# Reordered kernel head (adjacency split, score pipeline, load order) and the last batch's division moved to another engine

A Trainium2 kernel in raw Bass, reviewed for correctness before it was run.

## The reference

~~~python
import numpy as np
import jax
import jax.numpy as jnp
def _softmax(x, axis=-1):
    return jax.nn.softmax(x, axis=axis)
def _gelu(x):
    return jax.nn.gelu(x, approximate=True)
def _silu(x):
    return jax.nn.silu(x)
def _sigmoid(x):
    return jax.nn.sigmoid(x)
def _layernorm(x, axis=-1, eps=1e-05):
    m = jnp.mean(x, axis=axis, keepdims=True)
    v = jnp.var(x, axis=axis, keepdims=True)
    return (x - m) / jnp.sqrt(v + eps)
def _scatter_add(tgt, idx, src, axis=0):
    return tgt.at[idx].add(src)
def _segment_sum(src, seg, n):
    return jax.ops.segment_sum(src, seg, n)
kernel_name = 'mk_adj_resnorm_d1_adj_r2_9a4d7a'
def setup_inputs(seed: int=0):
    np.random.seed(seed)
    _w = jnp.asarray
    def _rec_inputs():
        import jax
        import jax.numpy as jnp
        _gk = jax.random.key(seed)
        x = -0.0005207 + 1.001 * jax.random.normal(jax.random.fold_in(_gk, 1), (8, 1024, 64), jnp.float32)
        _a = jax.random.bernoulli(jax.random.fold_in(_gk, 2), 0.0078125, (1024, 1024))
        _a = jnp.logical_or(_a, jnp.swapaxes(_a, -1, -2))
        _a = jnp.logical_or(_a, jnp.eye(1024, dtype=bool))
        _af = _a.astype(jnp.float32)
        _af = _af * jax.random.uniform(jax.random.fold_in(_gk, 3), (1024, 1024), jnp.float32, 0.05, 1)
        adj = _af
        return (x, adj)
    x, adj = _rec_inputs()
    def _L0_gnn_setup():
        import jax, jax.numpy as jnp
        import numpy as np
        B, N, C_IN, C_OUT = (16, 1024, 64, 64)
        key = jax.random.key(seed)
        ks = jax.random.split(key, 7)
        scale = 1.0 / np.sqrt(C_IN)
        return {'x': jax.random.normal(ks[0], (B, N, C_IN), dtype=jnp.float32), 'adj': jax.random.uniform(ks[1], (N, N), dtype=jnp.float32), 'Wq': jax.random.normal(ks[2], (C_OUT, C_IN), dtype=jnp.float32) * scale, 'bq': jax.random.normal(ks[3], (C_OUT,), dtype=jnp.float32) * scale, 'Wk': jax.random.normal(ks[4], (C_OUT, C_IN), dtype=jnp.float32) * scale, 'bk': jax.random.normal(ks[5], (C_OUT,), dtype=jnp.float32) * scale, 'Wv': jax.random.normal(ks[6], (C_OUT, C_IN), dtype=jnp.float32) * scale}
    _L0_gnn_all = _L0_gnn_setup()
    _L0_gnn_in = {k: v for k, v in _L0_gnn_all.items() if k in ('Wq', 'bq', 'Wk', 'bk', 'Wv')}
    del _L0_gnn_all
    return {'x': x, 'adj': adj, 'L0_gnn_Wq': _L0_gnn_in['Wq'], 'L0_gnn_bq': _L0_gnn_in['bq'], 'L0_gnn_Wk': _L0_gnn_in['Wk'], 'L0_gnn_bk': _L0_gnn_in['bk'], 'L0_gnn_Wv': _L0_gnn_in['Wv']}
def reference(x, adj, L0_gnn_Wq, L0_gnn_bq, L0_gnn_Wk, L0_gnn_bk, L0_gnn_Wv):
    import jax
    import jax.numpy as jnp
    def _L0_gnn_ref(x, adj, Wq, bq, Wk, bk, Wv):
        import jax, jax.numpy as jnp
        import numpy as np
        B, N, C_IN, C_OUT = (16, 1024, 64, 64)
        Q = jnp.einsum('bnc,oc->bno', x, Wq) + bq
        K = jnp.einsum('bnc,oc->bno', x, Wk) + bk
        V = jnp.einsum('bnc,oc->bno', x, Wv)
        score = jnp.einsum('bnc,bmc->bnm', Q, K)
        score = jax.nn.softmax(score, axis=1)
        score = jnp.einsum('bnm,mc->bnc', score, adj)
        out = jnp.einsum('bnm,bmc->bnc', score, V)
        return out
    x = _layernorm(x + _L0_gnn_ref(x, adj, L0_gnn_Wq, L0_gnn_bq, L0_gnn_Wk, L0_gnn_bk, L0_gnn_Wv), axis=-1)
    return x
_drawn_inputs = setup_inputs
def setup_inputs(seed=0):
    import zlib
    import numpy as np
    out = dict(_drawn_inputs(seed))
    spreads = {}
    factors = {}
    for name, (base, spread) in spreads.items():
        noise = np.random.default_rng([zlib.crc32(name.encode()), seed]).standard_normal(out[name].shape)
        drawn = base * np.exp(spread * noise) if base else spread * noise
        out[name] = jnp.asarray(drawn.astype(out[name].dtype))
    for name, factor in factors.items():
        out[name] = (out[name] * factor).astype(out[name].dtype)
    return out
~~~

## The kernel before

This version passed the check below.

~~~python
from contextlib import ExitStack
import concourse.bass as bass
from concourse import mybir
F32 = mybir.dt.float32
F32R = mybir.dt.float32r
ALU = mybir.AluOpType
ACT = mybir.ActivationFunctionType
AX_X = mybir.AxisListType.X
B, N, C = 8, 1024, 64
P = 128
NCH = N // P
BANK = 512
HALVES = N // BANK
STEPS = NCH // 2
EPS = 1e-5
SCORE_BUFS = 2
Y_BANKS = 2
RAW_ADJ = 2
ADJ_BUFS = 2
HEAD = 2
LOOPED = B - HEAD - 2
LAST = B - 1
HALF_K = NCH // HALVES
def bits(ap):
    return ap.bitcast(F32)
def gnn_resnorm_kernel(nc: bass.Bass, xT, xn, adjT, w_all, out):
    ctx = ExitStack()
    with ctx:
        def sb(name, shape, dt=F32):
            return ctx.enter_context(nc.sbuf_tensor(name, shape, dt))
        def pb(name, shape):
            return ctx.enter_context(nc.psum_tensor(name, shape, F32))
        def sem(name):
            return ctx.enter_context(nc.semaphore(name))
        weights = sb("weights", [P, 2 * P + 1])
        w_raw = weights[:, 0:P]
        wv = weights[:, P:2 * P]
        bias = weights[:, 2 * P:2 * P + 1]
        w_high = sb("w_high", [P, P], F32R)
        w_low = sb("w_low", [P, P], F32R)
        x_raw = sb("x_raw", [P, N])
        x_split = sb("x_split", [P, N], F32R)
        q_high = sb("q_high", [P, 2, N], F32R)
        q_low = sb("q_low", [P, 2, N], F32R)
        k_split = sb("k_split", [P, 2, N], F32R)
        x_nodes = sb("x_nodes", [P, NCH, B * C])
        xn_high = sb("xn_high", [P, NCH, B * C], F32R)
        xn_low = sb("xn_low", [P, NCH, B * C], F32R)
        adj_raw = sb("adj_raw", [P, RAW_ADJ, NCH * P])
        adj_high = sb("adj_high", [P, ADJ_BUFS, NCH * P], F32R)
        adj_low = sb("adj_low", [P, ADJ_BUFS, NCH * P], F32R)
        ax = sb("ax", [P, NCH, B * C])
        ax_scaled = sb("ax_scaled", [P, 2, NCH, C])
        probs = sb("probs", [P, 2, NCH, N])
        neg_max = sb("neg_max", [P, 2, NCH])
        sums = sb("sums", [P, 2, NCH])
        recip = sb("recip", [P, 2, NCH])
        agg = sb("agg", [P, N])
        y = sb("y", [P, NCH, C])
        cent = sb("cent", [P, NCH, C])
        normed = sb("normed", [P, NCH, C])
        stats = sb("stats", [P, NCH, 6])
        moments = sb("moments", [P, NCH, 2])
        var_eps = sb("var_eps", [P, NCH])
        rstd = sb("rstd", [P, NCH])
        neg_half = sb("neg_half", [P, NCH])
        start_mark = sb("start_mark", [P, 16])
        scores = [pb(f"scores{i}", [P, N]) for i in range(SCORE_BUFS)]
        acc = pb("acc", [P, N])
        misc = pb("misc", [P, N])
        xn_split = [sem(f"xn_split{i}") for i in range(4)]
        last_aggregated = [sem(f"last_aggregated{i}") for i in range(HALVES)]
        last_copied = [sem(f"last_copied{i}") for i in range(HALVES)]
        last_mixed = [sem(f"last_mixed{i}") for i in range(HALVES)]
        last_added = [sem(f"last_added{i}") for i in range(HALVES)]
        last_stats = [sem(f"last_stats{i}") for i in range(HALVES)]
        last_moments = [sem(f"last_moments{i}") for i in range(HALVES)]
        last_var = [sem(f"last_var{i}") for i in range(HALVES)]
        last_deviation = [sem(f"last_deviation{i}") for i in range(HALVES)]
        last_rstd = [sem(f"last_rstd{i}") for i in range(HALVES)]
        last_centered = [sem(f"last_centered{i}") for i in range(HALVES)]
        last_normalized = [sem(f"last_normalized{i}") for i in range(HALVES)]
        w_landed = sem("w_landed")
        x_landed = sem("x_landed")
        xn_landed = [sem(f"xn_landed{i}") for i in range(4)]
        adj_landed = [sem(f"adj_landed{i}") for i in range(RAW_ADJ)]
        q_doubled = [sem(f"q_doubled{i}") for i in range(2)]
        out_stored = sem("out_stored")
        projected = sem("projected")
        scores_ready = sem("scores_ready")
        ax_ready = sem("ax_ready")
        aggregated = sem("aggregated")
        mixed = sem("mixed")
        w_rounded = sem("w_rounded")
        x_rounded = sem("x_rounded")
        xn_rounded = [sem(f"xn_rounded{i}") for i in range(4)]
        adj_rounded = sem("adj_rounded")
        q_rounded = sem("q_rounded")
        k_rounded = sem("k_rounded")
        exp_done = sem("exp_done")
        agg_copied = sem("agg_copied")
        w_split = sem("w_split")
        q_split = sem("q_split")
        k_split_done = sem("k_split_done")
        max_done = sem("max_done")
        ax_copied = sem("ax_copied")
        recip_done = sem("recip_done")
        residual_added = sem("residual_added")
        stats_done = sem("stats_done")
        moments_done = sem("moments_done")
        var_done = sem("var_done")
        rstd_done = sem("rstd_done")
        constant_set = sem("constant_set")
        x_split_done = sem("x_split_done")
        adj_split = sem("adj_split")
        ax_divided = sem("ax_divided")
        centered = sem("centered")
        normalized = sem("normalized")
        XN_PARTS = len(xn_landed)
        XN_K = NCH // XN_PARTS
        FROM_ONE = (k_split_done, residual_added, agg_copied, scores_ready, mixed, centered,
                    aggregated, normalized, out_stored)
        def after(count):
            return count + 1
        def exp_count(batch, chunks):
            return batch * NCH + (chunks + SCORE_BUFS)
        def ax_count(group):
            return group + (1 + Y_BANKS)
        def half_k(h):
            return slice(h * HALF_K, (h + 1) * HALF_K)
        block = ctx.enter_context(nc.Block())
        @block.sync
        def _(sp):
            def load_x(batch):
                for half in range(2):
                    sp.dma_start(x_raw[half * C:(half + 1) * C, :], xT[batch]).then_inc(x_landed, 16)
            def load_adj(j):
                if j >= RAW_ADJ:
                    sp.wait_ge(adj_split, j - RAW_ADJ + 1)
                sp.dma_start(adj_raw[:, j % RAW_ADJ, :], adjT[j]).then_inc(adj_landed[j % RAW_ADJ], 16)
            load_x(0)
            for part in range(XN_PARTS):
                ks = slice(part * XN_K, (part + 1) * XN_K)
                sp.dma_start(x_nodes[:, ks, :], xn[:, ks, :]).then_inc(xn_landed[part], 16)
            def double_q(batch, par):
                sp.wait_ge(q_rounded, batch * HALVES + HALVES)
                sp.dma_start(bits(q_high[C:P, par, :]), bits(q_high[0:C, par, :])).then_inc(q_doubled[par], 16)
                sp.wait_ge(q_split, batch * HALVES + HALVES)
                sp.dma_start(bits(q_low[C:P, par, :]), bits(q_low[0:C, par, :])).then_inc(q_doubled[par], 16)
            load_adj(0)
            load_adj(1)
            double_q(0, 0)
            sp.wait_ge(x_split_done, 1)
            load_x(1)
            load_adj(2)
            sp.wait_ge(x_split_done, 2)
            load_x(2)
            double_q(1, 1)
            for j in range(3, 6):
                load_adj(j)
            sp.wait_ge(x_split_done, 3)
            load_x(3)
            load_adj(6)
            double_q(2, 0)
            load_adj(7)
            def store(b):
                sp.wait_ge(normalized, after(b + 1))
                sp.dma_start(out[b], normed[:, :, :]).then_inc(out_stored, 16)
            with sp.Fori(0, LOOPED // 2) as i:
                for par in range(2):
                    b = i * 2 + par
                    sp.wait_ge(x_split_done, b + HEAD + 2)
                    load_x(b + HEAD + 2)
                    double_q(b + HEAD + 1, 1 - par)
                    store(b)
            for b in range(LOOPED, LAST):
                if b + HEAD + 1 < B:
                    double_q(b + HEAD + 1, 1 - b % 2)
                store(b)
            for h in range(HALVES):
                sp.wait_ge(last_normalized[h], 1)
                sp.dma_start(out[LAST][:, h * HALF_K * C:(h + 1) * HALF_K * C],
                             normed[:, half_k(h), :]).then_inc(out_stored, 16)
            sp.wait_ge(out_stored, after(16 * (LAST + HALVES)))
        @block.tensor
        def _(pe):
            def project(batch):
                pe.wait_ge(x_split_done, batch + 1)
                pe.wait_ge(k_split_done, after(batch * HALVES))
                for h in range(HALVES):
                    cols = slice(h * BANK, (h + 1) * BANK)
                    nc.tensor.matmul(misc[:, cols], w_high[:, :], x_split[:, cols],
                                     start=True, stop=False)
                    nc.tensor.matmul(misc[:, cols], w_low[:, :], x_split[:, cols],
                                     start=False, stop=True).then_inc(projected, 1)
            def score(batch, par, u):
                if u == 0:
                    pe.wait_ge(q_doubled[par], (batch - par) * 16 + 32)
                    pe.wait_ge(k_split_done, after(batch * HALVES + HALVES))
                for s in range(2):
                    j = 2 * u + s
                    pe.wait_ge(exp_done, exp_count(batch, j + 1 - SCORE_BUFS))
                    for h in range(HALVES):
                        cols = slice(h * BANK, (h + 1) * BANK)
                        keys = k_split[:, par, j * P:(j + 1) * P]
                        nc.tensor.matmul(scores[s][:, cols], keys, q_high[:, par, cols],
                                         start=True, stop=False)
                        last = nc.tensor.matmul(scores[s][:, cols], keys, q_low[:, par, cols],
                                                start=False, stop=True)
                    last.then_inc(scores_ready, 1)
            def adj_times_x(group, u):
                pe.wait_ge(adj_split, group + 1)
                pe.wait_ge(ax_copied, group + 1)
                rows = acc[:, (u % Y_BANKS) * BANK:(u % Y_BANKS + 1) * BANK]
                a, b = adj_high[:, u % ADJ_BUFS, :], adj_low[:, u % ADJ_BUFS, :]
                for k in range(NCH):
                    if group == 0 and k % XN_K == 0:
                        pe.wait_ge(xn_split[k // XN_K], 1)
                    ms = slice(k * P, (k + 1) * P)
                    nc.tensor.matmul(rows, a[:, ms], xn_high[:, k, :], start=(k == 0), stop=False)
                    nc.tensor.matmul(rows, a[:, ms], xn_low[:, k, :], start=False, stop=False)
                    last = nc.tensor.matmul(rows, b[:, ms], xn_high[:, k, :], start=False,
                                            stop=(k == NCH - 1))
                last.then_inc(ax_ready, 1)
            def aggregate(b, par, u, into):
                if u == 0:
                    pe.wait_ge(ax_divided, b + 1)
                    pe.wait_ge(exp_done, exp_count(b, NCH))
                    if into is acc:
                        pe.wait_ge(agg_copied, after(b))
                for h in range(HALVES):
                    for s in range(2):
                        last = nc.tensor.matmul(
                            into[s * C:(s + 1) * C, h * BANK:(h + 1) * BANK],
                            ax_scaled[:, par, 2 * u + s, :],
                            probs[:, par, 2 * u + s, h * BANK:(h + 1) * BANK],
                            start=(u == 0), stop=(u == STEPS - 1))
                    if into is not acc and u == STEPS - 1:
                        last.then_inc(last_aggregated[h], 1)
                if into is acc:
                    last.then_inc(aggregated, 1)
            def mix(ks, done):
                for k in ks:
                    last = nc.tensor.matmul(misc[:, k * P:(k + 1) * P], agg[:, k * P:(k + 1) * P],
                                            wv, start=True, stop=True)
                last.then_inc(done, 1)
            pe.wait_ge(w_split, 1)
            project(0)
            score(0, 0, 0)
            for b in range(HEAD):
                for u in range(STEPS):
                    adj_times_x(b * STEPS + u, u)
                    if u == 0:
                        project(b + 1)
                    ahead = b * STEPS + u + 1
                    if ahead < HEAD * STEPS - 1:
                        score(ahead // STEPS, ahead // STEPS, ahead % STEPS)
            score(HEAD - 1, HEAD - 1, STEPS - 1)
            pe.wait_ge(ax_copied, ax_count(NCH - 1))
            def batch(b, par, scoring, projecting):
                for u in range(STEPS):
                    aggregate(b, par, u, acc)
                    if projecting and u == 0:
                        pe.wait_ge(residual_added, after(b))
                        project(b + HEAD + 1)
                    if scoring:
                        score(b + HEAD, par, u)
                if projecting:
                    pe.wait_ge(k_split_done, after((b + HEAD + 2) * HALVES))
                else:
                    pe.wait_ge(residual_added, after(b))
                pe.wait_ge(agg_copied, after(b + 1))
                mix(range(NCH), mixed)
            with pe.Fori(0, LOOPED // 2) as i:
                for par in range(2):
                    batch(i * 2 + par, par, True, True)
            for b in range(LOOPED, LAST - 1):
                batch(b, b % 2, b + HEAD < B, b + HEAD + 1 < B)
            for u in range(STEPS):
                aggregate(LAST - 1, (LAST - 1) % 2, u, acc)
            for u in range(STEPS):
                aggregate(LAST, LAST % 2, u, scores[0])
                if u == 1:
                    pe.wait_ge(residual_added, after(LAST - 1))
                    pe.wait_ge(agg_copied, after(LAST))
                    mix(range(NCH), mixed)
            pe.wait_ge(residual_added, after(LAST))
            for h in range(HALVES):
                pe.wait_ge(last_copied[h], 1)
                mix(range(h * HALF_K, (h + 1) * HALF_K), last_mixed[h])
        @block.scalar
        def _(act):
            act.dma_start(weights[:, :], w_all).then_inc(w_landed, 16)
            def round_x(batch):
                act.wait_ge(x_landed, batch * 32 + 32)
                if not isinstance(batch, int) or batch > 0:
                    act.wait_ge(projected, batch * HALVES)
                nc.scalar.activation(x_split[:, :], x_raw[:, :], ACT.Copy).then_inc(x_rounded, 1)
            def round_q(batch, par):
                for h in range(HALVES):
                    cols = slice(h * BANK, (h + 1) * BANK)
                    act.wait_ge(projected, batch * HALVES + (h + 1))
                    if not isinstance(batch, int) or batch > 1:
                        act.wait_ge(scores_ready, after((batch - 1) * NCH))
                    nc.scalar.activation(q_high[0:C, par, cols], misc[0:C, cols], ACT.Identity,
                                         bias=bias[0:C, :]).then_inc(q_rounded, 1)
            def round_k(batch, par):
                for h in range(HALVES):
                    cols = slice(h * BANK, (h + 1) * BANK)
                    act.wait_ge(projected, batch * HALVES + (h + 1))
                    nc.scalar.activation(k_split[C:P, par, cols], misc[C:P, cols], ACT.Identity,
                                         bias=bias[C:P, :]).then_inc(k_rounded, 1)
            def round_xn(part):
                act.wait_ge(xn_landed[part], 16)
                ks = slice(part * XN_K, (part + 1) * XN_K)
                nc.scalar.activation(xn_high[:, ks, :], x_nodes[:, ks, :], ACT.Copy).then_inc(xn_rounded[part], 1)
            def round_adj(group):
                act.wait_ge(adj_landed[group % RAW_ADJ], 16 * (group // RAW_ADJ + 1))
                act.wait_ge(ax_copied, group + 1)
                nc.scalar.activation(adj_high[:, group % ADJ_BUFS, :], adj_raw[:, group % RAW_ADJ, :],
                                     ACT.Copy).then_inc(adj_rounded, 1)
            def exps(batch, par, u, aggregating=None):
                if aggregating is not None:
                    act.wait_ge(aggregated, after(aggregating * STEPS + (u + 1)))
                for s in range(2):
                    j = 2 * u + s
                    act.wait_ge(max_done, batch * NCH + (j + 1))
                    nc.scalar.activation(probs[:, par, j, :], scores[s][:, :], ACT.Exp,
                                         bias=neg_max[:, par, j:j + 1],
                                         accum_out=sums[:, par, j:j + 1]).then_inc(exp_done, 1)
            act.wait_ge(w_landed, 16)
            nc.scalar.activation(w_high[:, :], w_raw, ACT.Copy).then_inc(w_rounded, 1)
            round_x(0)
            round_xn(0)
            round_q(0, 0)
            round_k(0, 0)
            round_xn(2)
            round_xn(3)
            round_adj(0)
            exps(0, 0, 0)
            round_adj(1)
            round_x(1)
            for b in range(HEAD):
                for u in range(STEPS):
                    if b * STEPS + u + 2 < NCH:
                        round_adj(b * STEPS + u + 2)
                    if u == 0:
                        round_q(b + 1, (b + 1) % 2)
                    if u == 1:
                        round_k(b + 1, (b + 1) % 2)
                    if u == 2:
                        round_x(b + 2)
                    ahead = b * STEPS + u + 1
                    if ahead < HEAD * STEPS - 1:
                        exps(ahead // STEPS, ahead // STEPS, ahead % STEPS)
            exps(HEAD - 1, HEAD - 1, STEPS - 1)
            def batch(b, par, scoring, projecting, splitting):
                for u in range(STEPS):
                    if u == STEPS - 1:
                        act.wait_ge(aggregated, after(b * STEPS + STEPS))
                        act.wait_ge(mixed, after(b))
                        nc.scalar.activation(agg[:, :], acc[:, :], ACT.Copy).then_inc(agg_copied, 1)
                    if projecting and u == 0:
                        round_q(b + HEAD + 1, 1 - par)
                    if projecting and u == 1:
                        round_k(b + HEAD + 1, 1 - par)
                    if splitting and u == 3:
                        round_x(b + HEAD + 2)
                    if scoring:
                        exps(b + HEAD, par, u, b)
            with act.Fori(0, LOOPED // 2) as i:
                for par in range(2):
                    batch(i * 2 + par, par, True, True, True)
            for b in range(LOOPED, LAST):
                batch(b, b % 2, b + HEAD < B, b + HEAD + 1 < B, b + HEAD + 2 < B)
            act.wait_ge(last_aggregated[0], 1)
            act.wait_ge(mixed, after(LAST))
            nc.scalar.activation(agg[:, 0:BANK], scores[0][:, 0:BANK], ACT.Copy).then_inc(last_copied[0], 1)
            for h in range(HALVES):
                act.wait_ge(last_var[h], 1)
                nc.scalar.activation(rstd[:, half_k(h)], var_eps[:, half_k(h)],
                                     ACT.Sqrt).then_inc(last_deviation[h], 1)
        @block.vector
        def _(dve):
            starts = [exp_done] * SCORE_BUFS + [ax_copied] * Y_BANKS + list(FROM_ONE)
            for n, semaphore in enumerate(starts):
                nc.vector.memset(start_mark[:, n:n + 1], 0.0).then_inc(semaphore, 1)
            def split_q(batch, par):
                for h in range(HALVES):
                    cols = slice(h * BANK, (h + 1) * BANK)
                    dve.wait_ge(q_rounded, batch * HALVES + (h + 1))
                    nc.vector.scalar_tensor_tensor(
                        out=q_low[0:C, par, cols], in0=misc[0:C, cols], scalar=bias[0:C, :],
                        in1=bits(q_high[0:C, par, cols]), op0=ALU.add, op1=ALU.subtract).then_inc(q_split, 1)
            def split_k(batch, par):
                for h in range(HALVES):
                    cols = slice(h * BANK, (h + 1) * BANK)
                    dve.wait_ge(k_rounded, batch * HALVES + (h + 1))
                    nc.vector.scalar_tensor_tensor(
                        out=k_split[0:C, par, cols], in0=misc[C:P, cols], scalar=bias[C:P, :],
                        in1=bits(k_split[C:P, par, cols]), op0=ALU.add, op1=ALU.subtract).then_inc(k_split_done, 1)
            def maxima(batch, par, u):
                for s in range(2):
                    j = 2 * u + s
                    dve.wait_ge(scores_ready, after(batch * NCH + (j + 1)))
                    nc.vector.tensor_reduce(neg_max[:, par, j:j + 1], scores[s][:, :], AX_X, ALU.max,
                                            negate=True).then_inc(max_done, 1)
            def reciprocals(batch, par):
                dve.wait_ge(exp_done, exp_count(batch, NCH))
                nc.vector.reciprocal(recip[:, par, :], sums[:, par, :]).then_inc(recip_done, 1)
            def residual_and_moments(b):
                dve.wait_ge(mixed, after(b + 1))
                dve.wait_ge(centered, after(b))
                nc.vector.tensor_tensor(y[:, :, :], misc[:, :].rearrange("p (k c) -> p k c", k=NCH)[:, :, 0:C],
                                        x_nodes[:, :, bass.ds(b * C, C)], ALU.add).then_inc(residual_added, 1)
                dve.wait_ge(residual_added, after(b + 1))
                for k in range(NCH):
                    last = nc.vector.bn_stats(stats[:, k, :], y[:, k, :])
                last.then_inc(stats_done, 1)
                dve.wait_ge(stats_done, b + 1)
                nc.vector.memset(start_mark[:, 0:1], 0.0)
                for k in range(NCH):
                    last = nc.vector.bn_aggr(moments[:, k, :], stats[:, k, :])
                last.then_inc(moments_done, 1)
                dve.wait_ge(moments_done, b + 1)
                dve.wait_ge(normalized, after(b))
                nc.vector.tensor_scalar(var_eps[:, :], moments[:, :, 1], EPS, None, ALU.add).then_inc(var_done, 1)
            def split_x(batch):
                dve.wait_ge(x_rounded, batch + 1)
                nc.vector.tensor_tensor(x_split[C:P, :], x_raw[C:P, :], bits(x_split[C:P, :]),
                                        ALU.subtract).then_inc(x_split_done, 1)
            def split_xn(part):
                ks = slice(part * XN_K, (part + 1) * XN_K)
                dve.wait_ge(xn_rounded[part], 1)
                nc.vector.tensor_tensor(xn_low[:, ks, :], x_nodes[:, ks, :], bits(xn_high[:, ks, :]),
                                        ALU.subtract).then_inc(xn_split[part], 1)
            dve.wait_ge(w_rounded, 1)
            nc.vector.tensor_tensor(w_low[:, :], w_raw, bits(w_high[:, :]), ALU.subtract).then_inc(w_split, 1)
            split_x(0)
            dve.wait_ge(xn_landed[1], 16)
            ks = slice(XN_K, 2 * XN_K)
            nc.vector.tensor_copy(xn_high[:, ks, :], x_nodes[:, ks, :]).then_inc(xn_rounded[1], 1)
            split_xn(1)
            split_q(0, 0)
            split_k(0, 0)
            split_xn(3)
            maxima(0, 0, 0)
            split_x(1)
            for b in range(HEAD):
                for u in range(STEPS):
                    group = b * STEPS + u
                    dve.wait_ge(ax_ready, group + 1)
                    nc.vector.tensor_copy(ax[:, group, :],
                                          acc[:, (u % Y_BANKS) * BANK:(u % Y_BANKS + 1) * BANK]).then_inc(ax_copied, 1)
                    ahead = group + 1
                    if ahead < HEAD * STEPS - 1:
                        maxima(ahead // STEPS, ahead // STEPS, ahead % STEPS)
                    if ahead == HEAD * STEPS - 1:
                        reciprocals(0, 0)
                    if u == 0:
                        split_q(b + 1, (b + 1) % 2)
                    if u == 1:
                        split_k(b + 1, (b + 1) % 2)
                    if u == 2:
                        split_x(b + 2)
            maxima(HEAD - 1, HEAD - 1, STEPS - 1)
            def batch(b, par, scoring, projecting, following):
                if following:
                    reciprocals(b + 1, 1 - par)
                for u in range(STEPS):
                    if scoring:
                        maxima(b + HEAD, par, u)
                    if projecting and u == 0:
                        split_q(b + HEAD + 1, 1 - par)
                    if projecting and u == 1:
                        split_k(b + HEAD + 1, 1 - par)
                residual_and_moments(b)
            with dve.Fori(0, LOOPED // 2) as i:
                for par in range(2):
                    batch(i * 2 + par, par, True, True, True)
            for b in range(LOOPED, LAST):
                batch(b, b % 2, b + HEAD < B, b + HEAD + 1 < B, b + 1 < B)
            dve.wait_ge(last_aggregated[1], 1)
            dve.wait_ge(mixed, after(LAST))
            nc.vector.tensor_copy(agg[:, BANK:N], scores[0][:, BANK:N]).then_inc(last_copied[1], 1)
            dve.wait_ge(centered, after(LAST))
            for h in range(HALVES):
                ks = half_k(h)
                dve.wait_ge(last_mixed[h], 1)
                nc.vector.tensor_tensor(y[:, ks, :], misc[:, :].rearrange("p (k c) -> p k c", k=NCH)[:, ks, 0:C],
                                        x_nodes[:, ks, LAST * C:B * C], ALU.add).then_inc(last_added[h], 1)
                dve.wait_ge(last_added[h], 1)
                for k in range(h * HALF_K, (h + 1) * HALF_K):
                    last = nc.vector.bn_stats(stats[:, k, :], y[:, k, :])
                last.then_inc(last_stats[h], 1)
                dve.wait_ge(last_stats[h], 1)
                for k in range(h * HALF_K, (h + 1) * HALF_K):
                    last = nc.vector.bn_aggr(moments[:, k, :], stats[:, k, :])
                last.then_inc(last_moments[h], 1)
                dve.wait_ge(last_moments[h], 1)
                dve.wait_ge(normalized, after(LAST))
                nc.vector.tensor_scalar(var_eps[:, ks], moments[:, ks, 1], EPS, None, ALU.add).then_inc(last_var[h], 1)
            dve.wait_ge(out_stored, after(16 * LAST))
            for h in range(HALVES):
                ks = half_k(h)
                dve.wait_ge(last_deviation[h], 1)
                nc.vector.reciprocal(recip[:, 0, ks], rstd[:, ks]).then_inc(last_rstd[h], 1)
                dve.wait_ge(last_rstd[h], 1)
                dve.wait_ge(last_centered[h], 1)
                nc.vector.tensor_tensor(normed[:, ks, :], cent[:, ks, :],
                                        recip[:, 0, ks].unsqueeze(2).broadcast_to([P, HALF_K, C]),
                                        ALU.mult).then_inc(last_normalized[h], 1)
        @block.gpsimd
        def _(pool):
            def split_x(batch):
                pool.wait_ge(x_rounded, batch + 1)
                nc.gpsimd.tensor_tensor(x_split[C:P, :], x_raw[C:P, :], bits(x_split[C:P, :]),
                                        ALU.subtract).then_inc(x_split_done, 1)
                pool.wait_ge(x_split_done, batch + 1)
            def divide_ax(b, par):
                pool.wait_ge(recip_done, b + 1)
                nc.gpsimd.tensor_tensor(ax_scaled[:, par, :, :], ax[:, :, bass.ds(b * C, C)],
                                        recip[:, par, :].unsqueeze(2).broadcast_to([P, NCH, C]),
                                        ALU.mult).then_inc(ax_divided, 1)
            def center(b):
                pool.wait_ge(moments_done, b + 1)
                pool.wait_ge(normalized, after(b))
                nc.gpsimd.tensor_tensor(cent[:, :, :], y[:, :, :],
                                        moments[:, :, 0:1].broadcast_to([P, NCH, C]),
                                        ALU.subtract).then_inc(centered, 1)
            def normalize(b):
                pool.wait_ge(var_done, b + 1)
                nc.gpsimd.tensor_tensor(rstd[:, :], var_eps[:, :], neg_half[:, :], ALU.pow).then_inc(rstd_done, 1)
                pool.wait_ge(rstd_done, b + 1)
                pool.wait_ge(centered, after(b + 1))
                pool.wait_ge(out_stored, after(b * 16))
                nc.gpsimd.tensor_tensor(normed[:, :, :], cent[:, :, :],
                                        rstd[:, :].unsqueeze(2).broadcast_to([P, NCH, C]),
                                        ALU.mult).then_inc(normalized, 1)
            nc.gpsimd.memset(neg_half[:, :], -0.5).then_inc(constant_set, 1)
            pool.wait_ge(constant_set, 1)
            for part in range(0, XN_PARTS, 2):
                pool.wait_ge(xn_rounded[part], 1)
                ks = slice(part * XN_K, (part + 1) * XN_K)
                nc.gpsimd.tensor_tensor(xn_low[:, ks, :], x_nodes[:, ks, :], bits(xn_high[:, ks, :]),
                                        ALU.subtract).then_inc(xn_split[part], 1)
            for j in range(NCH):
                pool.wait_ge(adj_rounded, j + 1)
                nc.gpsimd.tensor_tensor(adj_low[:, j % ADJ_BUFS, :], adj_raw[:, j % RAW_ADJ, :],
                                        bits(adj_high[:, j % ADJ_BUFS, :]), ALU.subtract).then_inc(adj_split, 1)
            pool.wait_ge(ax_copied, ax_count(NCH - 1))
            divide_ax(0, 0)
            def batch(b, par, splitting, following):
                if following:
                    pool.wait_ge(aggregated, after(b * STEPS))
                    divide_ax(b + 1, 1 - par)
                if splitting:
                    pool.wait_ge(ax_divided, b + 2)
                    split_x(b + HEAD + 2)
                center(b)
                normalize(b)
            with pool.Fori(0, LOOPED // 2) as i:
                for par in range(2):
                    batch(i * 2 + par, par, True, True)
            for b in range(LOOPED, LAST):
                batch(b, b % 2, b + HEAD + 2 < B, b + 1 < B)
            for h in range(HALVES):
                ks = half_k(h)
                pool.wait_ge(last_moments[h], 1)
                pool.wait_ge(normalized, after(LAST))
                nc.gpsimd.tensor_tensor(cent[:, ks, :], y[:, ks, :],
                                        moments[:, ks, 0:1].broadcast_to([P, HALF_K, C]),
                                        ALU.subtract).then_inc(last_centered[h], 1)
def kernel(x, adj, L0_gnn_Wq, L0_gnn_bq, L0_gnn_Wk, L0_gnn_bk, L0_gnn_Wv):
    import numpy as np
    import concourse.bacc as bacc
    from concourse.bass_utils import run_bass_kernel_spmd
    def laid(a):
        return np.ascontiguousarray(a)
    x, adj = np.asarray(x), np.asarray(adj)
    arrays = {
        "xT": laid(x.transpose(0, 2, 1)),
        "xn": laid(x.reshape(B, NCH, P, C).transpose(2, 1, 0, 3).reshape(P, NCH, B * C)),
        "adjT": laid(adj.reshape(NCH, P, NCH, P).transpose(0, 3, 2, 1).reshape(NCH, P, NCH * P)),
        "w_all": laid(np.hstack([
            np.tile(np.hstack([np.asarray(L0_gnn_Wq).T, np.asarray(L0_gnn_Wk).T]), (2, 1)),
            np.tile(np.asarray(L0_gnn_Wv).T, (2, 2)),
            np.hstack([np.asarray(L0_gnn_bq), np.asarray(L0_gnn_bk)]).reshape(P, 1)])),
    }
    nc = bacc.Bacc("TRN2", target_bir_lowering=False, num_devices=1)
    args = [nc.dram_tensor(name, a.shape, mybir.dt.from_np(a.dtype), kind="ExternalInput").ap()
            for name, a in arrays.items()]
    out = nc.dram_tensor("out", (B, P, NCH * C), F32, kind="ExternalOutput").ap()
    gnn_resnorm_kernel(nc, *args, out)
    r = run_bass_kernel_spmd(nc, [arrays], core_ids=[0])
    got = r.results[0]["out"]
    return laid(got.reshape(B, P, NCH, C).transpose(0, 2, 1, 3).reshape(B, N, C))
~~~

## The change

The change shortens the start and the tail of the kernel. Adjacency chunk 0 is loaded and rounded early and its low part is formed on the vector engine, so the first adj-times-x group need not wait for the pool engine to form it. The scores, maxima and exponentials of the first two batches now follow the adjacency group of the same step instead of running one step ahead. The last batch's `ax` is divided by its softmax sums on the vector engine, which takes that work off the pool queue near the end.

~~~diff
--- before.py
+++ after.py
@@ -68,8 +68,10 @@
         scores = [pb(f"scores{i}", [P, N]) for i in range(SCORE_BUFS)]
         acc = pb("acc", [P, N])
         misc = pb("misc", [P, N])
         xn_split = [sem(f"xn_split{i}") for i in range(4)]
+        first_adj_split = sem("first_adj_split")
+        last_divided = sem("last_divided")
         last_aggregated = [sem(f"last_aggregated{i}") for i in range(HALVES)]
         last_copied = [sem(f"last_copied{i}") for i in range(HALVES)]
         last_mixed = [sem(f"last_mixed{i}") for i in range(HALVES)]
         last_added = [sem(f"last_added{i}") for i in range(HALVES)]
@@ -134,21 +136,23 @@
             def load_x(batch):
                 for half in range(2):
                     sp.dma_start(x_raw[half * C:(half + 1) * C, :], xT[batch]).then_inc(x_landed, 16)
             def load_adj(j):
-                if j >= RAW_ADJ:
-                    sp.wait_ge(adj_split, j - RAW_ADJ + 1)
+                if j == RAW_ADJ:
+                    sp.wait_ge(first_adj_split, 1)
+                if j > RAW_ADJ:
+                    sp.wait_ge(adj_split, j - RAW_ADJ)
                 sp.dma_start(adj_raw[:, j % RAW_ADJ, :], adjT[j]).then_inc(adj_landed[j % RAW_ADJ], 16)
             load_x(0)
+            load_adj(0)
             for part in range(XN_PARTS):
                 ks = slice(part * XN_K, (part + 1) * XN_K)
                 sp.dma_start(x_nodes[:, ks, :], xn[:, ks, :]).then_inc(xn_landed[part], 16)
             def double_q(batch, par):
                 sp.wait_ge(q_rounded, batch * HALVES + HALVES)
                 sp.dma_start(bits(q_high[C:P, par, :]), bits(q_high[0:C, par, :])).then_inc(q_doubled[par], 16)
                 sp.wait_ge(q_split, batch * HALVES + HALVES)
                 sp.dma_start(bits(q_low[C:P, par, :]), bits(q_low[0:C, par, :])).then_inc(q_doubled[par], 16)
-            load_adj(0)
             load_adj(1)
             double_q(0, 0)
             sp.wait_ge(x_split_done, 1)
             load_x(1)
@@ -208,9 +212,12 @@
                         last = nc.tensor.matmul(scores[s][:, cols], keys, q_low[:, par, cols],
                                                 start=False, stop=True)
                     last.then_inc(scores_ready, 1)
             def adj_times_x(group, u):
-                pe.wait_ge(adj_split, group + 1)
+                if group == 0:
+                    pe.wait_ge(first_adj_split, 1)
+                else:
+                    pe.wait_ge(adj_split, group)
                 pe.wait_ge(ax_copied, group + 1)
                 rows = acc[:, (u % Y_BANKS) * BANK:(u % Y_BANKS + 1) * BANK]
                 a, b = adj_high[:, u % ADJ_BUFS, :], adj_low[:, u % ADJ_BUFS, :]
                 for k in range(NCH):
@@ -223,9 +230,12 @@
                                             stop=(k == NCH - 1))
                 last.then_inc(ax_ready, 1)
             def aggregate(b, par, u, into):
                 if u == 0:
-                    pe.wait_ge(ax_divided, b + 1)
+                    if into is acc:
+                        pe.wait_ge(ax_divided, b + 1)
+                    else:
+                        pe.wait_ge(last_divided, 1)
                     pe.wait_ge(exp_done, exp_count(b, NCH))
                     if into is acc:
                         pe.wait_ge(agg_copied, after(b))
                 for h in range(HALVES):
@@ -245,18 +255,14 @@
                                             wv, start=True, stop=True)
                 last.then_inc(done, 1)
             pe.wait_ge(w_split, 1)
             project(0)
-            score(0, 0, 0)
             for b in range(HEAD):
                 for u in range(STEPS):
                     adj_times_x(b * STEPS + u, u)
                     if u == 0:
                         project(b + 1)
-                    ahead = b * STEPS + u + 1
-                    if ahead < HEAD * STEPS - 1:
-                        score(ahead // STEPS, ahead // STEPS, ahead % STEPS)
-            score(HEAD - 1, HEAD - 1, STEPS - 1)
+                    score(b, b, u)
             pe.wait_ge(ax_copied, ax_count(NCH - 1))
             def batch(b, par, scoring, projecting):
                 for u in range(STEPS):
                     aggregate(b, par, u, acc)
@@ -330,15 +336,14 @@
                                          accum_out=sums[:, par, j:j + 1]).then_inc(exp_done, 1)
             act.wait_ge(w_landed, 16)
             nc.scalar.activation(w_high[:, :], w_raw, ACT.Copy).then_inc(w_rounded, 1)
             round_x(0)
+            round_adj(0)
             round_xn(0)
             round_q(0, 0)
-            round_k(0, 0)
             round_xn(2)
             round_xn(3)
-            round_adj(0)
-            exps(0, 0, 0)
+            round_k(0, 0)
             round_adj(1)
             round_x(1)
             for b in range(HEAD):
                 for u in range(STEPS):
@@ -349,12 +354,9 @@
                     if u == 1:
                         round_k(b + 1, (b + 1) % 2)
                     if u == 2:
                         round_x(b + 2)
-                    ahead = b * STEPS + u + 1
-                    if ahead < HEAD * STEPS - 1:
-                        exps(ahead // STEPS, ahead // STEPS, ahead % STEPS)
-            exps(HEAD - 1, HEAD - 1, STEPS - 1)
+                    exps(b, b, u)
             def batch(b, par, scoring, projecting, splitting):
                 for u in range(STEPS):
                     if u == STEPS - 1:
                         act.wait_ge(aggregated, after(b * STEPS + STEPS))
@@ -436,38 +438,42 @@
                                         ALU.subtract).then_inc(xn_split[part], 1)
             dve.wait_ge(w_rounded, 1)
             nc.vector.tensor_tensor(w_low[:, :], w_raw, bits(w_high[:, :]), ALU.subtract).then_inc(w_split, 1)
             split_x(0)
+            dve.wait_ge(adj_rounded, 1)
+            nc.vector.tensor_tensor(adj_low[:, 0, :], adj_raw[:, 0, :], bits(adj_high[:, 0, :]),
+                                    ALU.subtract).then_inc(first_adj_split, 1)
             dve.wait_ge(xn_landed[1], 16)
             ks = slice(XN_K, 2 * XN_K)
             nc.vector.tensor_copy(xn_high[:, ks, :], x_nodes[:, ks, :]).then_inc(xn_rounded[1], 1)
             split_xn(1)
             split_q(0, 0)
+            split_xn(3)
             split_k(0, 0)
-            split_xn(3)
-            maxima(0, 0, 0)
             split_x(1)
             for b in range(HEAD):
                 for u in range(STEPS):
                     group = b * STEPS + u
                     dve.wait_ge(ax_ready, group + 1)
                     nc.vector.tensor_copy(ax[:, group, :],
                                           acc[:, (u % Y_BANKS) * BANK:(u % Y_BANKS + 1) * BANK]).then_inc(ax_copied, 1)
-                    ahead = group + 1
-                    if ahead < HEAD * STEPS - 1:
-                        maxima(ahead // STEPS, ahead // STEPS, ahead % STEPS)
-                    if ahead == HEAD * STEPS - 1:
-                        reciprocals(0, 0)
+                    maxima(b, b, u)
                     if u == 0:
                         split_q(b + 1, (b + 1) % 2)
                     if u == 1:
                         split_k(b + 1, (b + 1) % 2)
                     if u == 2:
                         split_x(b + 2)
-            maxima(HEAD - 1, HEAD - 1, STEPS - 1)
+            reciprocals(0, 0)
             def batch(b, par, scoring, projecting, following):
                 if following:
                     reciprocals(b + 1, 1 - par)
+                if isinstance(b, int) and b + 1 == LAST:
+                    dve.wait_ge(recip_done, LAST + 1)
+                    dve.wait_ge(aggregated, after((LAST - 1) * STEPS))
+                    nc.vector.tensor_tensor(ax_scaled[:, LAST % 2, :, :], ax[:, :, LAST * C:B * C],
+                                            recip[:, LAST % 2, :].unsqueeze(2).broadcast_to([P, NCH, C]),
+                                            ALU.mult).then_inc(last_divided, 1)
                 for u in range(STEPS):
                     if scoring:
                         maxima(b + HEAD, par, u)
                     if projecting and u == 0:
@@ -543,9 +549,9 @@
                 pool.wait_ge(xn_rounded[part], 1)
                 ks = slice(part * XN_K, (part + 1) * XN_K)
                 nc.gpsimd.tensor_tensor(xn_low[:, ks, :], x_nodes[:, ks, :], bits(xn_high[:, ks, :]),
                                         ALU.subtract).then_inc(xn_split[part], 1)
-            for j in range(NCH):
+            for j in range(1, NCH):
                 pool.wait_ge(adj_rounded, j + 1)
                 nc.gpsimd.tensor_tensor(adj_low[:, j % ADJ_BUFS, :], adj_raw[:, j % RAW_ADJ, :],
                                         bits(adj_high[:, j % ADJ_BUFS, :]), ALU.subtract).then_inc(adj_split, 1)
             pool.wait_ge(ax_copied, ax_count(NCH - 1))
@@ -562,9 +568,9 @@
             with pool.Fori(0, LOOPED // 2) as i:
                 for par in range(2):
                     batch(i * 2 + par, par, True, True)
             for b in range(LOOPED, LAST):
-                batch(b, b % 2, b + HEAD + 2 < B, b + 1 < B)
+                batch(b, b % 2, b + HEAD + 2 < B, b + 1 < LAST)
             for h in range(HALVES):
                 ks = half_k(h)
                 pool.wait_ge(last_moments[h], 1)
                 pool.wait_ge(normalized, after(LAST))
~~~

## The check

The check is the build for the chip, then a run in the instruction-level simulator with its race detector on. The run must end, and the outputs must be finite and agree with the reference within bounds. The ways it can end:

A. it passes
B. a data race: two accesses to the same memory (SBUF, PSUM or DRAM) that nothing orders, a PSUM bank conflict among them
C. a semaphore race: a wait that different increments can meet, or an increment or clear that is not ordered with a wait and can change what the wait sees
D. deadlock or hang: instructions wait on each other for ever, whether the build finds the cycle, the simulator stops, or the run times out
E. NaN or inf turns up in an output or on the way
F. wrong values: finite, but they differ from the reference by more than the check allows
G. a read of memory that was never written or still holds another tile's data, or an access out of bounds
H. the build refuses the kernel: no space, an operand or instruction that the hardware rules do not allow, or a check of the builder such as low-precision accumulation
I. the chip stops the program with an error

## The review, before the run

**Adjacency counts.** `adj_split` is now incremented only for groups 1 to 7, so group g is done at value g.
- PE waits `first_adj_split >= 1` for group 0 and `adj_split >= group` otherwise. The largest wait is 7 and the final value is 7.
- `load_adj(j)` must wait for the split of j-2. For j=2 it waits on `first_adj_split`; for j=3..7 it waits on `adj_split >= 1..5`. Both match.
- Each split follows `adj_rounded`, so ACT's read of `adj_raw` is covered too.

**`adj_low` slot 0, now with two writers.** DVE writes it for group 0 and Pool for group 2. Pool needs `adj_rounded >= 3`. `round_adj(2)` needs `ax_copied >= 3`, which is two marks plus the copy of group 0, so PE has finished reading. The same chain protects `adj_high` slot 0 from DVE's read.

**Head deadlock, walked per engine.**
- DVE's new wait `adj_rounded >= 1` comes from ACT's `round_adj(0)`. That needs only the early DMA and a mark on `ax_copied`.
- PE's group 0 needs the four `xn_split` semaphores. Parts 2 and 3 are rounded after `round_q(0, 0)`, which needs `project(0)`, and that precedes group 0 on PE.
- `project(1)` needs `x_split_done >= 2` and `k_split_done >= 3`. Both are produced before DVE enters its group loop. `load_x(1)` sits behind `double_q(0, 0)`, which needs only `round_q` and `split_q` of batch 0.
- Within a step, `round_adj(group + 2)` waits for the copy of the current group. PE issues that group before `score(b, b, u)`, so this wait of ACT's does not need the score of the same step.
- `double_q(1, 1)` stands before `load_adj(3)`. Its inputs come from step u=0, and ACT needs chunk 3 only at u=1.
- `double_q(2, 0)` before `load_adj(7)` has the same shape in batch 1.

**Scores.** All three engines now make 16 chunk visits in (b, u) order. Chunk j waits for `exp_done >= 8b + j + 1`, with two marks, so chunk j-2 has been consumed. Exponentials wait on `max_done`, so DVE's read is covered as well.

**Reuse of parity 0.**
- `round_q(2, 0)` waits `scores_ready >= 9`.
- `round_k(2, 0)` relies on `projected`. `project(2)` comes after all of batch 0's scores on PE.

**`misc` banks.** With `round_k(0, 0)` delayed, ACT and DVE still touch different banks or different partition halves. `project(1)` waits for the last `split_k(0, 0)`, and that follows every other reader.

**Last division.** This place deserves the least trust.
- At b=6, DVE runs `reciprocals(7, 1)` and then waits `recip_done >= 8`. One reciprocal from the head plus seven give exactly 8, so DVE's read of its own result is fenced.
- `aggregated >= after(24)` = 25 is one mark plus 6×4, so batch 5 has finished with `ax_scaled[:, 1]`. That wait also orders DVE's earlier `ax` copies through PE's wait on `ax_copied`.
- Pool now divides for batches 0 to 6, giving `ax_divided` = 7, and PE asks for at most 7. The final aggregate asks for `last_divided` instead.
- The division precedes `residual_and_moments(6)`. That function waits on a `mixed` which PE issues only after `aggregate(LAST)` steps 0 and 1, so the placement avoids a cycle.
- The exponentials of batch 7 run in batch 5, so `exp_done >= 66` is reachable.

**Pool without its b=6 division.** `center(6)` keeps its own waits. `pool.wait_ge(ax_divided, b + 2)` runs only for b<4.

**`reciprocals(0, 0)` moved after the loop.** It only delays `divide_ax(0, 0)`. `sums[:, 0]` is next written by exponentials gated on `aggregated`.

**Semaphore races.** The two new semaphores each have one writer and one increment. Waits on `adj_rounded` meet increments from ACT alone. `q_doubled[0]` cannot gain batch 2's increments before PE's batch 0 wait, because `round_q(2, 0)` follows batch 0's scores.

**Operands and numerics.** The new vector instructions have the same form as `split_xn` and the final normalise: both SBUF inputs start at partition 0, and outputs to float32r tensors are already in use. The arithmetic is unchanged and no new buffer is allocated.

Chances: A 93%, B 2%, C 1%, D 2%, E 0.3%, F 0.7%, G 0.3%, H 0.5%, I 0.2%.

Forecast: A

## The result

The version passed the check.

## An earlier try

An earlier version of this change failed with a semaphore race:

~~~text
SemaphoreRace: Pool (I-1744) increments semaphore 166:adj_split from 1 to 2 and is not ordered after PE (I-180)'s wait for it >= 1, which can be met by DVE (I-1294) (incremented it to 1) and also by this update: on hardware the wait may pass after either.
~~~

From that version to this one:

~~~diff
--- before.py
+++ after.py
@@ -69,6 +69,8 @@
         acc = pb("acc", [P, N])
         misc = pb("misc", [P, N])
         xn_split = [sem(f"xn_split{i}") for i in range(4)]
+        first_adj_split = sem("first_adj_split")
+        last_divided = sem("last_divided")
         last_aggregated = [sem(f"last_aggregated{i}") for i in range(HALVES)]
         last_copied = [sem(f"last_copied{i}") for i in range(HALVES)]
         last_mixed = [sem(f"last_mixed{i}") for i in range(HALVES)]
@@ -135,8 +137,10 @@
                 for half in range(2):
                     sp.dma_start(x_raw[half * C:(half + 1) * C, :], xT[batch]).then_inc(x_landed, 16)
             def load_adj(j):
-                if j >= RAW_ADJ:
-                    sp.wait_ge(adj_split, j - RAW_ADJ + 1)
+                if j == RAW_ADJ:
+                    sp.wait_ge(first_adj_split, 1)
+                if j > RAW_ADJ:
+                    sp.wait_ge(adj_split, j - RAW_ADJ)
                 sp.dma_start(adj_raw[:, j % RAW_ADJ, :], adjT[j]).then_inc(adj_landed[j % RAW_ADJ], 16)
             load_x(0)
             load_adj(0)
@@ -209,7 +213,10 @@
                                                 start=False, stop=True)
                     last.then_inc(scores_ready, 1)
             def adj_times_x(group, u):
-                pe.wait_ge(adj_split, group + 1)
+                if group == 0:
+                    pe.wait_ge(first_adj_split, 1)
+                else:
+                    pe.wait_ge(adj_split, group)
                 pe.wait_ge(ax_copied, group + 1)
                 rows = acc[:, (u % Y_BANKS) * BANK:(u % Y_BANKS + 1) * BANK]
                 a, b = adj_high[:, u % ADJ_BUFS, :], adj_low[:, u % ADJ_BUFS, :]
@@ -224,7 +231,10 @@
                 last.then_inc(ax_ready, 1)
             def aggregate(b, par, u, into):
                 if u == 0:
-                    pe.wait_ge(ax_divided, b + 1)
+                    if into is acc:
+                        pe.wait_ge(ax_divided, b + 1)
+                    else:
+                        pe.wait_ge(last_divided, 1)
                     pe.wait_ge(exp_done, exp_count(b, NCH))
                     if into is acc:
                         pe.wait_ge(agg_copied, after(b))
@@ -431,7 +441,7 @@
             split_x(0)
             dve.wait_ge(adj_rounded, 1)
             nc.vector.tensor_tensor(adj_low[:, 0, :], adj_raw[:, 0, :], bits(adj_high[:, 0, :]),
-                                    ALU.subtract).then_inc(adj_split, 1)
+                                    ALU.subtract).then_inc(first_adj_split, 1)
             dve.wait_ge(xn_landed[1], 16)
             ks = slice(XN_K, 2 * XN_K)
             nc.vector.tensor_copy(xn_high[:, ks, :], x_nodes[:, ks, :]).then_inc(xn_rounded[1], 1)
@@ -462,7 +472,7 @@
                     dve.wait_ge(aggregated, after((LAST - 1) * STEPS))
                     nc.vector.tensor_tensor(ax_scaled[:, LAST % 2, :, :], ax[:, :, LAST * C:B * C],
                                             recip[:, LAST % 2, :].unsqueeze(2).broadcast_to([P, NCH, C]),
-                                            ALU.mult).then_inc(ax_divided, 1)
+                                            ALU.mult).then_inc(last_divided, 1)
                 for u in range(STEPS):
                     if scoring:
                         maxima(b + HEAD, par, u)
~~~

## Which parts matter

Each of these was run through the same check:

- the change without its part at lines 150 to 227 (from `load_adj(0)`) of the kernel before: failed with a data race ("RaceCondition: Single-core race (core 0) / WRITE(adj_raw) without proper synchronization with prior op WRITE(adj_raw) that updates adj_landed0 to 16, but this WRITE only waited on adj_landed0 >= 0. Both are SDMA packets (numbered per (queue, engine) ring, over the whole run, in the order their producers registered them): prior is packets on HWDGE queue of SP (qSPDynamicHW) engines 0,1,2,3,4,5,6,7,8,9,10,11,12,13,14,15 (#2 on engine 0); current is packets on HWDGE queue of SP (qSPDynamicHW) engines 0,1,2,3,4,5,6,7,8,9,10,11,12,13,14,15 (#7 on engine 0): s")
- the change without its part at lines 470 to 566 (from `for u in range(STEPS):`) of the kernel before: failed with a data race ("RaceCondition: Single-core race (core 0) / WRITE(adj_low) without proper synchronization with prior op READ(adj_low) which is PE instruction #7, but this WRITE is only synchronized with PE instructions through #4. / Prior Instruction I-183 :  PE Matmult out=[dt.float32@acc_set:[[1024, 128], [1, 512]]] in=[dt.float32r@xn_high_set:[[4096, 128], [1, 512]], dt.float32r@adj_low_set:[[2048, 128], [1, 128]]] start_tensor_calc=False stop_tensor_calc=False tile_size=(128, 128) tile_position=(0, 0) ")

## Why

**Group 0's split: one writer and its own semaphore.** DVE forms `adj_low[:, 0, :]` and signals `first_adj_split`. Pool starts at `for j in range(1, NCH):` and is the only engine that increments `adj_split`, seven times. Group g therefore finishes at value g, which is what `pe.wait_ge(adj_split, group)` and `sp.wait_ge(adj_split, j - RAW_ADJ)` ask for.

The earlier try decides this point. There DVE and Pool both incremented `adj_split`. The tool rejected it because PE's wait for 1 "can be met by DVE (I-1294) (incremented it to 1) and also by this update" from Pool. The count was right, but Pool's increment was not ordered after PE's wait, and by reading nothing orders Pool's first increment after DVE's.

**Pool's loop must skip group 0.** The run without the part at lines 470 to 566 puts back `range(NCH)`, and Pool writes slot 0 a second time. The tool reports a write of `adj_low` against the read by PE instruction #7, ordered only through #4. `project(0)` issues 2 × 2 = 4 matmuls, and group 0's third matmul, the first to read `adj_low`, is the seventh.

The writer's name is cut from the message, but Pool's extra write fits. Pool first waits for `xn_rounded[2]`, which ACT sets after `round_q(0, 0)`, and that waits for both halves of `projected`. Pool's write for group 2 does not fit, since it needs `adj_rounded` at 3, hence `ax_copied` at 3, hence group 0 copied out.

That run also removed the DVE division and restored Pool's. PE would then wait for a `last_divided` that nobody increments. By reading that is a hang; the run stopped earlier, so it is not run.

**The load was moved, not copied.** The run without the part at lines 150 to 227 kept the early `load_adj(0)` and the old one too. The second transfer wrote `adj_raw` with no wait, and the tool reported write against write on `adj_landed0`. In the passing version slot 0 is next written by `load_adj(2)`, behind `sp.wait_ge(first_adj_split, 1)`. That wait follows DVE's read, which follows ACT's through `adj_rounded`.

The same run restored `pe.wait_ge(adj_split, group + 1)`. Group 7 would want 8 from seven increments, a hang by reading (not run).

**The last division.** DVE writes `ax_scaled[:, 1]` after `recip_done` reaches 8 and `aggregated` reaches 1 + 6 × 4 = 25, so batch 5's reads are over. PE waits on `last_divided` before the last aggregate, and on `ax_divided` only up to 7, which Pool alone supplies.

The earlier try signalled `ax_divided` from DVE. By reading, nothing orders that increment after Pool's division for batch 6, so PE's wait for 7 could have been met too soon. The message shown names only `adj_split`; this second place is not run by itself.

**The new score order.** PE, ACT and DVE all visit chunks as `score(b, b, u)`, `exps(b, b, u)` and `maxima(b, b, u)` after the group of the same step. ACT's `round_adj(group + 2)` waits for `ax_copied` at group + 3, the copy of the current group. PE issues that group before the score, so no cycle forms. Moving only one engine to the new order could have formed one; not run.

The evidence does not settle whether the reordering makes the kernel faster, nor does any run isolate the score reordering.

## On a chip

The simulator pass does not show that the moved work saves time on a chip. The SBUF page of the Trainium skill states that a vector instruction with two SBUF inputs contends with a GpSimd instruction that reads SBUF, and the second to start blocks; both subtractions and the DVE division have two such inputs. No chip run is shown.

## The review in hindsight

The forecast was right. The deciding step was the count "`adj_split` is now incremented only for groups 1 to 7, so group g is done at value g", together with "The two new semaphores each have one writer and one increment". The earlier try had neither of these semaphores and failed where DVE and Pool both incremented `adj_split`.

The walk of `adj_low` slot 0, "DVE writes it for group 0 and Pool for group 2", covers the place where the run with Pool's loop restored raced. The check that the last division starts only after batch 5 has finished and that PE asks `ax_divided` for at most 7 closed the other move.

No real flaw shows. The review names the last division as least trusted, while the earlier try and both runs with a part left out failed first in the adjacency path, which the review had also closed with numbers.

## What to carry to other kernels

When one item of a counted series moves to another engine and nothing orders the two engines' increments, give that item its own semaphore, or order them. The earlier try kept a correct total on a shared one and still failed, because either engine's increment could meet the wait. Then point the waits for that item at the new semaphore, lower by one each wait on the old series that counted past it (here `adj_split` shifts, while `ax_divided`, which lost its last item, does not), check whether any remaining wait relied on the count to cover the moved item, and remove the old producer and the old load: in the runs above, one left in place became a second writer of a buffer in use.
